# A change to a kernel

A Trainium2 kernel in raw Bass. Each change is traced through the code before it is run; then its result is given, and at the end why.

## The inputs

From the reference program:

~~~python
kernel_name = 'mk_conv_preact_d1_conv_nchw256_61aab5'
_drawn_inputs = setup_inputs
def setup_inputs(seed: int = 0):
    np.random.seed(seed)
    _w = jnp.asarray
    def _rec_inputs():
        import jax
        import jax.numpy as jnp
        _gk = jax.random.key(seed)
        x = -0.0002928 + 1 * jax.random.normal(jax.random.fold_in(_gk, 1), (4, 256, 64, 64), jnp.float32)
        return x
    x = _rec_inputs()
    def _L0_conv_setup():
        import jax, jax.numpy as jnp
        import numpy as np
        B, C, H, W = (4, 256, 64, 64)
        CQ = C // 4
        key = jax.random.key(seed)
        k1, k2, k3, k4, k5 = jax.random.split(key, 5)
        x = jax.random.normal(k1, (B, C, H, W), dtype=jnp.float32)
        Wq = jax.random.normal(k2, (CQ, C), dtype=jnp.float32) * (1.0 / np.sqrt(C))
        Wk = jax.random.normal(k3, (CQ, C), dtype=jnp.float32) * (1.0 / np.sqrt(C))
        Wv = jax.random.normal(k4, (C, C), dtype=jnp.float32) * (1.0 / np.sqrt(C))
        gamma = jax.random.normal(k5, (1,), dtype=jnp.float32)
        return {'x': x, 'Wq': Wq, 'Wk': Wk, 'Wv': Wv, 'gamma': gamma}
    _L0_conv_all = _L0_conv_setup()
    _L0_conv_in = {k: v for k, v in _L0_conv_all.items() if k in ('Wq', 'Wk', 'Wv', 'gamma', )}
    del _L0_conv_all
    return {
        "x": x,
        "L0_conv_Wq": _L0_conv_in["Wq"],
        "L0_conv_Wk": _L0_conv_in["Wk"],
        "L0_conv_Wv": _L0_conv_in["Wv"],
        "L0_conv_gamma": _L0_conv_in["gamma"],
    }
def setup_inputs(seed=0):
    import zlib
    import numpy as np
    out = dict(_drawn_inputs(seed))
    spreads = {}
    factors = {}
    for name, (base, spread) in spreads.items():
        noise = np.random.default_rng([zlib.crc32(name.encode()), seed]).standard_normal(out[name].shape)
        drawn = base * np.exp(spread * noise) if base else spread * noise
        out[name] = jnp.asarray(drawn.astype(out[name].dtype))
    for name, factor in factors.items():
        out[name] = (out[name] * factor).astype(out[name].dtype)
    return out
~~~

## The kernel

This version passes the check below. Lines that stand in the diff are not repeated here, as marked.

~~~python
import concourse.bass as bass
from concourse import mybir
from contextlib import ExitStack
def groupnorm_attention(nc, x, wqT, wkT, wvT, gamma, out):
    f32, f16, i32 = mybir.dt.float32, mybir.dt.float16, mybir.dt.int32
    ALU, ACT, AX = mybir.AluOpType, mybir.ActivationFunctionType, mybir.AxisListType
    BATCH, C, N = x.shape
    P = 128
    H = C // P
    CQ = wqT.shape[1]
# ... lines 11 to 16 stand in the diff
    VW = C + 2 + C
    VL0 = C + 2
# ... lines 19 to 30 stand in the diff
        def sb(name, shape, dt):
            return ctx.enter_context(nc.sbuf_tensor(name, shape, dt))
        def sem(name):
            return ctx.enter_context(nc.semaphore(name))
        F1 = sb("F1", [P, N], f16)
        F2 = sb("F2", [P, N], f16)
        G1 = sb("G1", [P, N], f16)
        G2 = sb("G2", [P, N], f16)
        FL = sb("FL", [CQ, N], f16)
        V = sb("V", [P, T * VW], f16)
        XH = sb("XH", [P, H, N], f16)
        XL = sb("XL", [P, H, N], f16)
        wqk = sb("wqk", [P, H, P], f32)
        wv = sb("wv", [P, H, C], f32)
        wqkh = sb("wqkh", [P, H, P], f16)
        wqkl = sb("wqkl", [P, H, P], f16)
        wvh = sb("wvh", [P, H, C], f16)
        wvl = sb("wvl", [P, H, C], f16)
        gam = sb("gam", [P, 1], f32)
        ident = sb("ident", [P, P], f32)
        ident16 = sb("ident16", [P, P], f16)
        PF = sb("PF", [P, RING, CH], f32)
        PH = sb("PH", [P, RING, CH], f16)
        PL = sb("PL", [P, RING, CH], f16)
# ... lines 55 to 64 stand in the diff
        rden = sb("rden", [P, MT], f32)
        stats = sb("stats", [P, H, NCH, 6], f32)
        mv = sb("mv", [P, H, 2], f32)
        cm = sb("cm", [P, 32], f32)
        cv = sb("cv", [P, 32], f32)
        tm = sb("tm", [P, NG, GN], f32)
        tv = sb("tv", [P, NG, GN], f32)
        gmean = sb("gmean", [P, NG], f32)
        gvar = sb("gvar", [P, NG], f32)
        gr = sb("gr", [P, NG], f32)
        gt = sb("gt", [P, NG], f32)
        bm = sb("bm", [P, NG, GN], f32)
        br = sb("br", [P, NG, GN], f32)
        nmean = sb("nmean", [P, 32], f32)
        nrstd = sb("nrstd", [P, 32], f32)
        rscale = sb("rscale", [P, H], f32)
        rbias = sb("rbias", [P, H], f32)
        O = ctx.enter_context(nc.psum_tensor("O", [P, MT, 512], f32))
        S = ctx.enter_context(nc.psum_tensor("S", [P, 2, 512], f32))
# ... lines 84 to 105 stand in the diff
        st_ready = sem("st_ready")
        st_bank_free = sem("st_bank_free")
        max_step = sem("max_step")
        mpair_ready = sem("mpair_ready")
        mrow_psum = sem("mrow_psum")
        mrow_ready = sem("mrow_ready")
        s_ready = sem("s_ready")
        exp_done = sem("exp_done")
        pl_ready = sem("pl_ready")
        o_ready = sem("o_ready")
        rden_ready = sem("rden_ready")
        osb_ready = sem("osb_ready")
        ot_ready = sem("ot_ready")
        res_ready = sem("res_ready")
        out_ready = sem("out_ready")
        block = ctx.enter_context(nc.Block())
        ds = bass.ds
        @block.sync
        def _(sp):
            for q in range(4):
                sp.dma_start(x0[:, :, q * N // 4:(q + 1) * N // 4],
                             xv[0, :, :, q * N // 4:(q + 1) * N // 4]).then_inc(x0_in[q], 16)
            sp.dma_start(wqk[:, :, 0:CQ], wqT.rearrange("(h p) q -> p h q", p=P)).then_inc(w_in, 16)
# ... lines 129 to 139 stand in the diff
                    cols = slice(half * N // 2, (half + 1) * N // 2)
# ... lines 141 to 157 stand in the diff
            pool.memset(F2[0:CQ, :], 0.0).then_inc(consts, 1)
            pool.memset(G2[0:CQ, :], 0.0).then_inc(consts, 1)
            pool.memset(V[:, :].rearrange("p (t w) -> p t w", w=VW)[:, :, C:C + 1], 1.0).then_inc(consts, 1)
            pool.memset(ident[:, :], 0.0).then_inc(consts, 1)
            pool.memset(ident16[:, :], 0.0).then_inc(consts, 1)
            pool.wait_ge(consts, 5)
            pool.memset(F2[0:2, :], 1.0).then_inc(consts, 1)
            pool.wait_ge(consts, 6)
            pool.memset(F2[0:1, :], ROWM).then_inc(consts, 1)
# ... lines 167 to 172 stand in the diff
            def transposed_scores(j, i, q, sigma, bank):
                pe.wait_ge(st_bank_free, sigma + 1)
                mm(ST[:, bank, :], G1[:, ds(j * CH + i * P, P)], F1[:, ds(q * CH, CH)],
                   start=True, stop=True).then_inc(st_ready, 1)
            def scores(j, t, bank):
                mm(S[:, bank, :], F1[:, ds(t * P, P)], G1[:, ds(j * CH, CH)], start=True, stop=False)
                mm(S[:, bank, :], F2[:, ds(t * P, P)], G2[:, ds(j * CH, CH)],
                   start=False, stop=True).then_inc(s_ready, 1)
            def weigh(t, slot, i, first=False, last=False):
                ph = PH[:, slot, i * P:(i + 1) * P]
                mm(O[:, i, 0:C + 1], ph, V[:, ds(t * VW, C + 1)], start=first, stop=False)
                mm(O[:, i, 0:C], ph, V[:, ds(t * VW + VL0, C)], start=False, stop=False)
                return mm(O[:, i, 0:C + 1], PL[:, slot, i * P:(i + 1) * P], V[:, ds(t * VW, C + 1)],
                          start=False, stop=last)
            def maxima_to_rows(c):
                pe.wait_ge(mpair_ready, c + 1)
                for i in range(MT):
                    m = mm(ST[0:2, 0, i * P:(i + 1) * P], mpair[:, i, :], ident16[:, :], start=True, stop=True)
                m.then_inc(mrow_psum, 1)
            def group(j, c, g, half, first=False, st=0):
                for k in range(GRP):
                    t = GRP * g + k
                    tau = c * T + t
                    pe.wait_ge(exp_done, tau + GRP - 1)
                    scores(j, t + GRP, k % 2)
# ... lines 198 to 203 stand in the diff
                                              (c + 1) * T + 2 * t + i // 2, i // 2)
                        if st == 1 and i == 1:
# ... lines 206 to 212 stand in the diff
                    group(j, c, 2 * p, 0, st=1 * more)
                    group(j, c, 2 * p + 1, 1, st=1 * more)
                for k in range(GRP):
                    t = T - RING + k
                    if more and k == 2:
                        maxima_to_rows(c + 1)
                    pe.wait_ge(exp_done, c * T + t + GRP - 1)
                    scores(j, t + GRP, k % 2)
                    pe.wait_ge(pl_ready, c * T + t + 1)
                    for i in range(MT):
                        weigh(t, k, i)
# ... lines 224 to 238 stand in the diff
                        m = nc.tensor.transpose(ST[:, h, i * P:(i + 1) * P], OSB[:, i, h * P:(h + 1) * P],
                                                ident[:, :])
                m.then_inc(ot_ready, 1)
            pe.wait_ge(consts, 9)
            pe.wait_ge(w_split, 2)
            with pe.Fori(0, BATCH) as b:
                with pe.Fori(0, NCH // MT) as r:
# ... lines 246 to 278 stand in the diff
                chunk(b, NCH - 1, False)
        @block.scalar
        def _(act):
            def exps(c, g, half, k):
                act.wait_ge(s_ready, c * T + GRP * g + k + 1)
# ... lines 284 to 290 stand in the diff
                with act.Fori(1, T // RING - 1) as p:
                    for k in range(GRP):
                        exps(c, 2 * p, 0, k)
                    for k in range(GRP):
                        exps(c, 2 * p + 1, 1, k)
                for k in range(GRP):
# ... lines 297 to 326 stand in the diff
                        n = ds(i * CH, CH)
# ... lines 328 to 345 stand in the diff
            def coefficients(n):
                base = n * COEF
                done = [0]
                def step(ins):
                    done[0] += 1
                    ins.then_inc(coef_step, 1)
                    dve.wait_ge(coef_step, base + done[0])
                for h in range(H):
                    last = ve.bn_aggr(mv[:, h, :], stats[:, h, :, :].rearrange("p a b -> p (a b)"))
                step(last)
                ve.tensor_copy(cm[:, 0:H], mv[:, :, 0])
                step(ve.tensor_copy(cv[:, 0:H], mv[:, :, 1]))
                flat = "p a b -> p (a b)"
                ve.transpose(tm[:, :, :].rearrange(flat), cm[:, :])
                step(ve.transpose(tv[:, :, :].rearrange(flat), cv[:, :]))
                step(ve.tensor_reduce(gmean[:, :], tm[:, :, :], axis=AX.X, op=ALU.add))
                step(ve.tensor_scalar(gmean[:, :], gmean[:, :], 1.0 / GN, None, ALU.mult))
                spread = gmean[:, :].unsqueeze(2).to_broadcast([P, NG, GN])
                ve.tensor_copy(bm[:, :, :], spread)
                step(ve.tensor_tensor(tm[:, :, :], tm[:, :, :], spread, ALU.subtract))
                step(ve.tensor_tensor(tm[:, :, :], tm[:, :, :], tm[:, :, :], ALU.mult))
                step(ve.tensor_tensor(tv[:, :, :], tv[:, :, :], tm[:, :, :], ALU.add))
                step(ve.tensor_reduce(gvar[:, :], tv[:, :, :], axis=AX.X, op=ALU.add))
                step(ve.tensor_scalar(gvar[:, :], gvar[:, :], 1.0 / GN, EPS, ALU.mult, ALU.add))
                step(ve.tensor_scalar(gt[:, :].bitcast(i32), gvar[:, :].bitcast(i32), 1, None,
                                      ALU.logical_shift_right))
                step(ve.tensor_scalar(gr[:, :].bitcast(i32), gt[:, :].bitcast(i32), -1.0, float(RSQRT_GUESS),
                                      ALU.mult, ALU.add))
                for _ in range(3):
                    step(ve.scalar_tensor_tensor(gt[:, :], gr[:, :], -0.5, gr[:, :], ALU.mult, ALU.mult))
                    step(ve.tensor_tensor(gt[:, :], gt[:, :], gvar[:, :], ALU.mult))
                    step(ve.scalar_tensor_tensor(gr[:, :], gt[:, :], 1.5, gr[:, :], ALU.add, ALU.mult))
                ve.transpose(nmean[:, :], bm[:, :, :].rearrange(flat))
# ... lines 379 to 396 stand in the diff
            def max_pair(c):
                dve.wait_ge(st_bank_free, 2 + (c + 1) * T)
                ve.tensor_reduce(mxc[:, :], mx[:, :, :], axis=AX.X, op=ALU.max).then_inc(max_step, 1)
                dve.wait_ge(max_step, 2 * c + 1)
                ve.tensor_scalar(mpair[:, :, 0], mxc[:, :], -1.0 / ROWM, None, ALU.mult).then_inc(max_step, 1)
                dve.wait_ge(max_step, 2 * c + 2)
                ve.scalar_tensor_tensor(mpair[:, :, 1], mpair[:, :, 0], -ROWM, mxc[:, :],
                                        ALU.mult, ALU.subtract).then_inc(mpair_ready, 1)
            def low_part(c, g, half, k):
# ... lines 406 to 412 stand in the diff
                        w = 2 * (GRP * g + k)
                        if more:
                            maxima(w % MT, w // MT, (c + 1) * T + w, 0)
                        low_part(c, g + 1, (g + 1) % 2, k)
                        if more:
                            maxima(w % MT + 1, w // MT, (c + 1) * T + w + 1, 1)
                with dve.Fori(1, T // RING - 1) as p:
                    for half in range(2):
                        g = 2 * p + half
                        for k in range(GRP):
                            if more:
                                maxima(k, g + 2, (c + 1) * T + RING + GRP * g + k, k % 2)
# ... lines 425 to 451 stand in the diff
                    ve.tensor_tensor(RES[:, h, :], ST[:, h, :], RES[:, h, :], ALU.add).then_inc(out_ready, 1)
            ve.memset(cm[:, :], 0.0).then_inc(st_bank_free, 1)
# ... lines 454 to 485 stand in the diff
                        n = ds(i * CH, CH)
                        dve.wait_ge(proj_hi, b * PROJ + i + 1)
# ... lines 488 to 510 stand in the diff
    from concourse.bass_utils import run_bass_kernel_spmd
    f32 = mybir.dt.float32
    x = np.ascontiguousarray(inputs["x"])
    b, c, hh, ww = x.shape
    arrays = {
        "x": x.reshape(b, c, hh * ww),
        "wqT": np.ascontiguousarray(np.transpose(inputs["L0_conv_Wq"])),
        "wkT": np.ascontiguousarray(np.transpose(inputs["L0_conv_Wk"])),
        "wvT": np.ascontiguousarray(np.transpose(inputs["L0_conv_Wv"])),
        "gamma": np.ascontiguousarray(np.broadcast_to(np.asarray(inputs["L0_conv_gamma"]).reshape(1, 1), (128, 1))),
    }
    nc = bacc.Bacc("TRN2", target_bir_lowering=False, num_devices=1)
    args = [nc.dram_tensor(n, a.shape, f32, kind="ExternalInput").ap() for n, a in arrays.items()]
    out = nc.dram_tensor("out", (b, c, hh * ww), f32, kind="ExternalOutput").ap()
    groupnorm_attention(nc, *args, out)
    r = run_bass_kernel_spmd(nc, [arrays], core_ids=[0])
    return r.results[0]["out"].reshape(b, c, hh, ww)
~~~

## The check

Each version is built for the chip and then run in the instruction-level simulator with its race detector on. The run must end, and the outputs must be finite and agree with the reference within bounds. A version can fail by a data race, a semaphore race, a deadlock, NaN or inf, wrong values, a read of memory that it has not written, or a refusal by the build. The simulator fills memory that was never written with NaN and refuses most reads of bytes that still belong to an earlier tile.

## Change 1, to the kernel above

~~~diff
--- before.py
+++ after.py
@@ -11,6 +11,8 @@
     CH = 512
     NCH = N // CH
     T = N // P
+    NPC = 4
+    PC = N // NPC
     MT = CH // P
     GRP = 4
     RING = 2 * GRP
@@ -19,12 +21,13 @@
     GN = 8
     NG = 32 // GN
     PROJ = NCH + T
+    VR = 3
     EPS = 1e-5
     SHIFT = 8.0
     ROWM = 64.0
     RSQRT_GUESS = 0x5F3759DF
     COEF = 22
-    assert 2 * CQ == P and C == H * P and T == 32 and NCH == 8
+    assert 2 * CQ == P and C == H * P and T == 32 and NCH == 8 and T == VR * NCH + 8
     xv = x.rearrange("b (h p) n -> b p h n", p=P)
     ov = out.rearrange("b (h p) n -> b p h n", p=P)
     with ExitStack() as ctx:
@@ -55,10 +58,9 @@
         OSB = sb("OSB", [P, MT, C], f32)
         RES = sb("RES", [P, H, CH], f32)
         x0 = sb("x0", [P, H, N], f32)
-        xin_norm = sb("xin_norm", [P, H, CH], f32)
-        xin_stat = sb("xin_stat", [P, H, CH], f32)
+        xin = sb("xin", [P, H, PC], f32)
         xin_res = sb("xin_res", [P, H, CH], f32)
-        XNF = sb("XNF", [P, H, CH], f32)
+        XNF = sb("XNF", [P, H, PC], f32)
         mx = sb("mx", [P, MT, NCH], f32)
         mxc = sb("mxc", [P, MT], f32)
         mpair = sb("mpair", [P, MT, 2], f16)
@@ -84,22 +86,21 @@
         ST = ctx.enter_context(nc.psum_tensor("ST", [P, 2, 512], f32))
         w_in = sem("w_in")
         x0_in = [sem(f"x0_in{i}") for i in range(4)]
-        x1_in = sem("x1_in")
-        norm_in = sem("norm_in")
-        stat_in = sem("stat_in")
+        xin_in = sem("xin_in")
         res_in = sem("res_in")
         fg_moved = [sem("fg_moved0"), sem("fg_moved1")]
         out_stored = sem("out_stored")
         consts = sem("consts")
         w_split = sem("w_split")
         w_hi = sem("w_hi")
-        x1_stats = sem("x1_stats")
-        stats_done = sem("stats_done")
+        xin_read = sem("xin_read")
+        res_coefs = sem("res_coefs")
         coef_step = sem("coef_step")
         coefs_ready = sem("coefs_ready")
+        x0_normal = sem("x0_normal")
         xn_ready = sem("xn_ready")
         xh_ready = sem("xh_ready")
-        xl_ready = sem("xl_ready")
+        xl_ready = [sem("xl_ready0"), sem("xl_ready1")]
         proj_ready = sem("proj_ready")
         proj_hi = sem("proj_hi")
         proj_bank_free = sem("proj_bank_free")
@@ -129,11 +130,6 @@
             sp.dma_start(wqk[:, :, CQ:P], wkT.rearrange("(h p) q -> p h q", p=P)).then_inc(w_in, 16)
             sp.dma_start(wv[:, :, :], wvT.rearrange("(h p) v -> p h v", p=P)).then_inc(w_in, 16)
             sp.dma_start(gam[:, :], gamma).then_inc(w_in, 16)
-            x1 = PF[:, :, :].rearrange("p r n -> p (r n)").rearrange("p (h n) -> p h n", h=H)
-            for half in range(2):
-                if half:
-                    sp.wait_ge(x1_stats, 1)
-                sp.dma_start(x1, xv[1, :, :, half * N // 2:(half + 1) * N // 2]).then_inc(x1_in, 16)
             with sp.Fori(0, BATCH) as b:
                 for half in range(2):
                     sp.wait_ge(proj_bank_free, b * PROJ + 4 + 4 * (half + 1))
@@ -141,17 +137,22 @@
                     sp.dma_start(F1[CQ:P, cols], FL[:, cols]).then_inc(fg_moved[half], 16)
                     sp.dma_start(F2[CQ:P, cols], F1[0:CQ, cols]).then_inc(fg_moved[half], 16)
                     sp.dma_start(G1[0:CQ, cols], G1[CQ:P, cols]).then_inc(fg_moved[half], 16)
-                with sp.Fori(0, NCH) as j:
-                    c = b * NCH + j
-                    col = ds(j * CH, CH)
-                    sp.wait_ge(res_ready, 2 * c + 1)
-                    sp.dma_start(xin_res[:, :, :], xv[b, :, :, col]).then_inc(res_in, 16)
-                    sp.wait_ge(xn_ready, c + NCH)
-                    sp.dma_start(xin_norm[:, :, :], xv[(b + 1) % BATCH, :, :, col]).then_inc(norm_in, 16)
-                    sp.wait_ge(stats_done, c + 1)
-                    sp.dma_start(xin_stat[:, :, :], xv[(b + 2) % BATCH, :, :, col]).then_inc(stat_in, 16)
-                    sp.wait_ge(out_ready, 2 * c + 3)
-                    sp.dma_start(ov[b, :, :, col], RES[:, :, :]).then_inc(out_stored, 16)
+                after = sp.snap((b + 1) % BATCH)
+                for norm in range(2):
+                    with sp.Fori(norm * NPC, (norm + 1) * NPC) as j:
+                        c = b * NCH + j
+                        sp.wait_ge(res_ready, 2 * c + 1)
+                        sp.dma_start(xin_res[:, :, :], xv[b, :, :, ds(j * CH, CH)]).then_inc(res_in, 16)
+                        if norm:
+                            sp.wait_ge(xin_read, b * NPC + NPC + 2)
+                            sp.wait_ge(xn_ready, b * NPC + j - NPC + 1)
+                        else:
+                            sp.wait_ge(xn_ready, b * NPC + 1)
+                            sp.wait_ge(xin_read, b * NPC + j + 2)
+                        sp.dma_start(xin[:, :, :],
+                                     xv[after, :, :, ds((j - norm * NPC) * PC, PC)]).then_inc(xin_in, 16)
+                        sp.wait_ge(out_ready, 2 * c + 3)
+                        sp.dma_start(ov[b, :, :, ds(j * CH, CH)], RES[:, :, :]).then_inc(out_stored, 16)
             sp.wait_ge(out_stored, 16 * BATCH * NCH + 1)
         @block.gpsimd
         def _(pool):
@@ -167,6 +168,10 @@
             for m in (ident, ident16):
                 pool.affine_select(out=m[:, :], in_=m[:, :], compare_op=ALU.not_equal, fill=1.0,
                                    base=0, pattern=[[-1, P]], channel_multiplier=1).then_inc(consts, 1)
+            for q in range(NPC):
+                pool.wait_ge(xh_ready, 2 * q + 2)
+                cols = slice(q * PC, (q + 1) * PC)
+                pool.tensor_tensor(XL[:, 1, cols], x0[:, 1, cols], XH[:, 1, cols], ALU.subtract).then_inc(xl_ready[1], 1)
         @block.tensor
         def _(pe):
             mm = nc.tensor.matmul
@@ -198,6 +203,8 @@
                     pe.wait_ge(pl_ready, tau + 1)
                     for i in range(MT):
                         weigh(t, half * GRP + k, i, first=first and k == 0)
+                        if first and st and k == 0 and i == 1:
+                            pe.wait_ge(out_ready, 2 * c + 1)
                         if st == 2 and i % 2:
                             w = 2 * k + i // 2
                             transposed_scores(j + 1, w % MT, 2 * g + w // MT,
@@ -206,7 +213,6 @@
                             transposed_scores(j + 1, k, g + 2, (c + 1) * T + RING + t, k % 2)
             def chunk(b, j, more):
                 c = b * NCH + j
-                pe.wait_ge(out_ready, 2 * c + 1)
                 group(j, c, 0, 0, first=True, st=2 * more)
                 group(j, c, 1, 1, st=2 * more)
                 with pe.Fori(1, T // RING - 1) as p:
@@ -224,15 +230,16 @@
                 if more:
                     pe.wait_ge(mrow_ready, c + 2)
                 for i in range(MT):
-                    if more:
-                        pe.wait_ge(exp_done, c * T + T + i - 1)
-                        scores(j + 1, i, i % 2)
                     for k in range(GRP):
                         t = T - GRP + k
                         if i == 0:
                             pe.wait_ge(pl_ready, c * T + t + 1)
                         w = weigh(t, GRP + k, i, last=k == GRP - 1)
                     w.then_inc(o_ready, 1)
+                    if more:
+                        pe.wait_ge(exp_done, c * T + T + i - 1)
+                        scores(j + 1, i, i % 2)
+                pe.wait_ge(out_ready, 2 * c + 1)
                 for i in range(MT):
                     pe.wait_ge(osb_ready, c * MT + i + 1)
                     for h in range(H):
@@ -246,33 +253,44 @@
                     for k in range(MT):
                         i = MT * r + k
                         n = ds(i * CH, CH)
-                        pe.wait_ge(xl_ready, b * NCH + i + 2)
+                        for h in range(H):
+                            pe.wait_ge(xl_ready[h], b * NPC + 2 * r + k // 2 + 1)
                         pe.wait_ge(proj_bank_free, b * PROJ + i + 1)
                         for h in range(H):
                             mm(O[:, k, :], wqkh[:, h, :], XH[:, h, n], start=h == 0, stop=False)
                             mm(O[:, k, :], wqkl[:, h, :], XH[:, h, n], start=False, stop=False)
                             m = mm(O[:, k, :], wqkh[:, h, :], XL[:, h, n], start=False, stop=h == H - 1)
                         m.then_inc(proj_ready, 1)
+                def values(i, k, lag):
+                    pe.wait_ge(proj_bank_free, b * PROJ + NCH + i + MT - lag + 1)
+                    for h in range(H):
+                        xh, xl = XH[:, h, ds(i * P, P)], XL[:, h, ds(i * P, P)]
+                        mm(O[:, k, 0:C], xh, wvh[:, h, :], start=h == 0, stop=False)
+                        mm(O[:, k, 0:C], xh, wvl[:, h, :], start=False, stop=False)
+                        m = mm(O[:, k, 0:C], xl, wvh[:, h, :], start=False, stop=h == H - 1)
+                    m.then_inc(proj_ready, 1)
                 for half in range(2):
                     with pe.Fori(half * NCH // 2, (half + 1) * NCH // 2) as r:
                         for k in range(MT):
-                            i = MT * r + k
-                            n = ds(i * P, P)
-                            pe.wait_ge(proj_bank_free, b * PROJ + NCH + i + 1)
-                            for h in range(H):
-                                mm(O[:, k, 0:C], XH[:, h, n], wvh[:, h, :], start=h == 0, stop=False)
-                                mm(O[:, k, 0:C], XH[:, h, n], wvl[:, h, :], start=False, stop=False)
-                                m = mm(O[:, k, 0:C], XL[:, h, n], wvh[:, h, :], start=False, stop=h == H - 1)
-                            m.then_inc(proj_ready, 1)
+                            if k < VR:
+                                values(VR * r + k, k, VR)
                             if k == 0:
                                 pe.wait_ge(out_ready, 2 * NCH * b + 1)
                                 pe.wait_ge(fg_moved[half], 48 * (b + 1))
-                            transposed_scores(0, k, r, b * NCH * T + i, k % 2)
+                            transposed_scores(0, k, r, b * NCH * T + MT * r + k, k % 2)
+                for i in range(4):
+                    values(VR * NCH + i, i, VR)
                 maxima_to_rows(b * NCH)
-                pe.wait_ge(mrow_ready, b * NCH + 1)
-                for k in range(GRP):
+                for k in range(GRP):
+                    if k % 2 == 0:
+                        values(VR * NCH + 4 + k, k, MT)
+                        values(VR * NCH + 5 + k, k + 1, MT)
+                    if k == 0:
+                        pe.wait_ge(mrow_ready, b * NCH + 1)
                     if k >= 2:
                         pe.wait_ge(exp_done, b * NCH * T + k - 1)
+                    if k == GRP - 1:
+                        pe.wait_ge(proj_bank_free, (b + 1) * PROJ + MT)
                     scores(0, k, k % 2)
                 with pe.Fori(0, NCH - 1) as j:
                     chunk(b, j, True)
@@ -284,7 +302,7 @@
                 slot = half * GRP + k
                 nc.scalar.activation(PH[:, slot, :], S[:, k % 2, :], ACT.Exp, bias=SHIFT)
                 nc.scalar.activation(PF[:, slot, :], S[:, k % 2, :], ACT.Exp, bias=SHIFT).then_inc(exp_done, 1)
-            def chunk(b, j, more):
+            def chunk(b, j, more, norm):
                 c = b * NCH + j
                 for k in range(GRP):
                     exps(c, 1, 1, k)
@@ -297,30 +315,33 @@
                     exps(c, NCH - 2, 0, k)
                 for k in range(GRP):
                     exps(c, NCH - 1, 1, k)
-                    if k == 1:
-                        act.wait_ge(coefs_ready, b + 2)
-                        act.wait_ge(res_in, 16 * (c + 1))
-                        act.wait_ge(out_stored, 16 * c + 1)
-                        for h in range(H):
-                            nc.scalar.activation(RES[:, h, :], xin_res[:, h, :], ACT.Identity,
-                                                 scale=rscale[:, h:h + 1], bias=rbias[:, h:h + 1]).then_inc(res_ready, 1)
-                    if k == 2:
-                        round_piece(j, NCH + c)
+                    if k < 2:
+                        if k == 0:
+                            act.wait_ge(res_coefs, b + 1)
+                            act.wait_ge(res_in, 16 * (c + 1))
+                            act.wait_ge(out_stored, 16 * c + 1)
+                        nc.scalar.activation(RES[:, k, :], xin_res[:, k, :], ACT.Identity,
+                                             scale=rscale[:, k:k + 1], bias=rbias[:, k:k + 1]).then_inc(res_ready, 1)
+                    elif norm:
+                        if k == 2:
+                            act.wait_ge(xn_ready, b * NPC + j - NPC + 2)
+                        nc.scalar.copy(XH[:, k - 2, ds((j - NPC) * PC, PC)], XNF[:, k - 2, :]).then_inc(xh_ready, 1)
                 if more:
                     act.wait_ge(mrow_psum, c + 2)
                     nc.scalar.copy(G2[0:2, ds((j + 1) * CH, CH)], ST[0:2, 0, :]).then_inc(mrow_ready, 1)
                     for k in range(GRP):
                         exps(c + 1, 0, 0, k)
-            def round_piece(j, n):
-                act.wait_ge(xn_ready, n + 1)
-                nc.scalar.copy(XH[:, :, ds(j * CH, CH)], XNF[:, :, :]).then_inc(xh_ready, 1)
             act.wait_ge(w_in, 64)
             nc.scalar.copy(wqkh[:, :, :], wqk[:, :, :])
             nc.scalar.copy(wvh[:, :, :], wv[:, :, :]).then_inc(w_hi, 1)
-            with act.Fori(0, NCH) as j:
-                round_piece(j, j)
-            act.wait_ge(coefs_ready, 1)
+            for q in range(NPC):
+                act.wait_ge(x0_normal, q + 1)
+                for h in range(H):
+                    nc.scalar.copy(XH[:, h, q * PC:(q + 1) * PC], x0[:, h, q * PC:(q + 1) * PC]).then_inc(xh_ready, 1)
             with act.Fori(0, BATCH) as b:
+                def round_values(i, k):
+                    act.wait_ge(proj_ready, b * PROJ + NCH + i + 1)
+                    nc.scalar.copy(V[:, ds(i * VW, C)], O[:, k, 0:C]).then_inc(proj_hi, 1)
                 with act.Fori(0, NCH // MT) as r:
                     for k in range(MT):
                         i = MT * r + k
@@ -328,18 +349,23 @@
                         act.wait_ge(proj_ready, b * PROJ + i + 1)
                         nc.scalar.copy(F1[0:CQ, n], O[0:CQ, k, :])
                         nc.scalar.copy(G1[CQ:P, n], O[CQ:P, k, :]).then_inc(proj_hi, 1)
-                with act.Fori(0, T // MT) as r:
-                    for k in range(MT):
-                        i = MT * r + k
-                        act.wait_ge(proj_ready, b * PROJ + NCH + i + 1)
-                        nc.scalar.copy(V[:, ds(i * VW, C)], O[:, k, 0:C]).then_inc(proj_hi, 1)
+                with act.Fori(0, NCH) as r:
+                    for k in range(VR):
+                        round_values(VR * r + k, k)
+                for i in range(4):
+                    round_values(VR * NCH + i, i)
                 act.wait_ge(mrow_psum, b * NCH + 1)
                 nc.scalar.copy(G2[0:2, 0:CH], ST[0:2, 0, :]).then_inc(mrow_ready, 1)
                 for k in range(GRP):
+                    if k % 2 == 0:
+                        round_values(VR * NCH + 4 + k, k)
+                        round_values(VR * NCH + 5 + k, k + 1)
                     exps(b * NCH, 0, 0, k)
-                with act.Fori(0, NCH - 1) as j:
-                    chunk(b, j, True)
-                chunk(b, NCH - 1, False)
+                with act.Fori(0, NPC) as j:
+                    chunk(b, j, True, False)
+                with act.Fori(NPC, NCH - 1) as j:
+                    chunk(b, j, True, True)
+                chunk(b, NCH - 1, False, True)
         @block.vector
         def _(dve):
             ve = nc.vector
@@ -379,18 +405,8 @@
                 step(ve.tensor_copy(br[:, :, :], gr[:, :].unsqueeze(2).to_broadcast([P, NG, GN])))
                 assert done[0] == COEF
                 ve.transpose(nrstd[:, :], br[:, :, :].rearrange(flat)).then_inc(coefs_ready, 1)
-            def normalise_piece(src, n):
-                dve.wait_ge(xl_ready, n + 1)
-                for h in range(H):
-                    last = ve.tensor_scalar(XNF[:, h, :], src(h), nmean[:, h:h + 1], nrstd[:, h:h + 1],
-                                            ALU.subtract, ALU.mult)
-                last.then_inc(xn_ready, 1)
-            def split_piece(j, n):
-                dve.wait_ge(xh_ready, n + 1)
-                for h in range(H):
-                    last = ve.tensor_tensor(XL[:, h, ds(j * CH, CH)], XNF[:, h, :], XH[:, h, ds(j * CH, CH)],
-                                            ALU.subtract)
-                last.then_inc(xl_ready, 1)
+            def normalise(dst, src, h):
+                return ve.tensor_scalar(dst, src, nmean[:, h:h + 1], nrstd[:, h:h + 1], ALU.subtract, ALU.mult)
             def maxima(i, q, sigma, bank):
                 dve.wait_ge(st_ready, sigma + 1)
                 ve.tensor_reduce(mx[:, i, ds(q, 1)], ST[:, bank, :], axis=AX.X, op=ALU.max).then_inc(st_bank_free, 1)
@@ -406,7 +422,7 @@
                 dve.wait_ge(exp_done, c * T + GRP * g + k + 1)
                 slot = half * GRP + k
                 ve.tensor_tensor(PL[:, slot, :], PF[:, slot, :], PH[:, slot, :], ALU.subtract).then_inc(pl_ready, 1)
-            def chunk(b, j, more):
+            def chunk(b, j, more, norm):
                 c = b * NCH + j
                 for g in range(2):
                     for k in range(GRP):
@@ -425,27 +441,35 @@
                             low_part(c, g + 1, 1 - half, k)
                 if more:
                     max_pair(c + 1)
-                dve.wait_ge(norm_in, 16 * (c + 1))
+                n = NPC * (b + 1) + j - NPC
                 for k in range(GRP):
                     low_part(c, NCH - 1, 1, k)
                     if k == 0:
+                        dve.wait_ge(xin_in, 16 * (c + 1))
+                    if k < 2 and not norm:
+                        for h in range(H):
+                            last = ve.bn_stats(stats[:, h, ds(2 * j + k, 1), :], xin[:, h, k * CH:(k + 1) * CH])
+                        if k == 1:
+                            last.then_inc(xin_read, 1)
+                    if k == 0 and norm:
                         dve.wait_ge(coefs_ready, b + 2)
-                        normalise_piece(lambda h: xin_norm[:, h, :], NCH + c)
-                    if k == 1:
-                        dve.wait_ge(stat_in, 16 * (c + 1))
+                        dve.wait_ge(xl_ready[1], n)
                         for h in range(H):
-                            last = ve.bn_stats(stats[:, h, ds(j, 1), :], xin_stat[:, h, :])
-                        last.then_inc(stats_done, 1)
-                    if k == 2:
-                        split_piece(j, NCH + c)
+                            last = normalise(XNF[:, h, :], xin[:, h, :], h)
+                        last.then_inc(xn_ready, 1)
                 for i in range(MT):
-                    if more:
-                        low_part(c + 1, 0, 0, i)
                     dve.wait_ge(o_ready, c * MT + i + 1)
                     ve.reciprocal(rden[:, i:i + 1], O[:, i, C:C + 1]).then_inc(rden_ready, 1)
                     dve.wait_ge(rden_ready, c * MT + i + 1)
                     ve.tensor_scalar(OSB[:, i, :], O[:, i, 0:C], rden[:, i:i + 1], gam[:, :],
                                      ALU.mult, ALU.mult).then_inc(osb_ready, 1)
+                    if more:
+                        low_part(c + 1, 0, 0, i)
+                    if norm and i < H:
+                        dve.wait_ge(xh_ready, 2 * n + i + 1)
+                        cols = ds((j - NPC) * PC, PC)
+                        ve.tensor_tensor(XL[:, i, cols], XNF[:, i, :], XH[:, i, cols],
+                                         ALU.subtract).then_inc(xl_ready[i], 1)
                 dve.wait_ge(res_ready, 2 * c + 3)
                 dve.wait_ge(ot_ready, c + 1)
                 for h in range(H):
@@ -454,32 +478,37 @@
             ve.memset(cv[:, :], 1.0).then_inc(st_bank_free, 1)
             for k in range(MT):
                 ve.memset(mpair[:, k, :], 0.0).then_inc(proj_bank_free, 1)
-            for k, credited in enumerate((xl_ready, out_ready, res_ready, out_stored)):
+            ve.memset(gmean[:, :], 0.0).then_inc(xn_ready, 1)
+            for k, credited in enumerate((xin_read, out_ready, res_ready, out_stored)):
                 ve.memset(rden[:, k:k + 1], 0.0).then_inc(credited, 1)
-            for q in range(4):
+            for q in range(NPC):
                 dve.wait_ge(x0_in[q], 16)
-                for a in range(q * NCH // 4, (q + 1) * NCH // 4):
+                for a in range(q * PC // CH, (q + 1) * PC // CH):
                     for h in range(H):
                         last = ve.bn_stats(stats[:, h, a, :], x0[:, h, a * CH:(a + 1) * CH])
-            last.then_inc(stats_done, 1)
-            dve.wait_ge(stats_done, 1)
+            last.then_inc(xin_read, 1)
+            dve.wait_ge(xin_read, 2)
             coefficients(0)
             dve.wait_ge(coefs_ready, 1)
-            dve.wait_ge(w_hi, 1)
-            ve.tensor_tensor(wqkl[:, :, :], wqk[:, :, :], wqkh[:, :, :], ALU.subtract).then_inc(w_split, 1)
-            ve.tensor_tensor(wvl[:, :, :], wv[:, :, :], wvh[:, :, :], ALU.subtract).then_inc(w_split, 1)
-            with dve.Fori(0, NCH) as j:
-                normalise_piece(lambda h: x0[:, h, ds(j * CH, CH)], j)
-                split_piece(j, j)
-            x1 = PF[:, :, :].rearrange("p r n -> p (r n)").rearrange("p (h n) -> p h n", h=H)
-            for half in range(2):
-                dve.wait_ge(x1_in, 16 * (half + 1))
-                for a in range(NCH // 2):
+            for q in range(NPC + 1):
+                if q < NPC:
                     for h in range(H):
-                        last = ve.bn_stats(stats[:, h, half * NCH // 2 + a, :], x1[:, h, a * CH:(a + 1) * CH])
-                last.then_inc(x1_stats, 1)
-            dve.wait_ge(x1_stats, 2)
+                        last = normalise(x0[:, h, q * PC:(q + 1) * PC], x0[:, h, q * PC:(q + 1) * PC], h)
+                    last.then_inc(x0_normal, 1)
+                if q > 0:
+                    dve.wait_ge(xh_ready, 2 * q)
+                    cols = slice((q - 1) * PC, q * PC)
+                    ve.tensor_tensor(XL[:, 0, cols], x0[:, 0, cols], XH[:, 0, cols],
+                                     ALU.subtract).then_inc(xl_ready[0], 1)
+                if q == 0:
+                    dve.wait_ge(w_hi, 1)
+                    ve.tensor_tensor(wqkl[:, :, :], wqk[:, :, :], wqkh[:, :, :], ALU.subtract).then_inc(w_split, 1)
+                    ve.tensor_tensor(wvl[:, :, :], wv[:, :, :], wvh[:, :, :], ALU.subtract).then_inc(w_split, 1)
             with dve.Fori(0, BATCH) as b:
+                def split_values(i, k):
+                    dve.wait_ge(proj_hi, b * PROJ + NCH + i + 1)
+                    ve.tensor_tensor(V[:, ds(i * VW + VL0, C)], O[:, k, 0:C], V[:, ds(i * VW, C)],
+                                     ALU.subtract).then_inc(proj_bank_free, 1)
                 with dve.Fori(0, NCH // MT) as r:
                     for k in range(MT):
                         i = MT * r + k
@@ -488,23 +517,29 @@
                         ve.tensor_tensor(FL[:, n], O[0:CQ, k, :], F1[0:CQ, n], ALU.subtract)
                         ve.tensor_tensor(G2[CQ:P, n], O[CQ:P, k, :], G1[CQ:P, n],
                                          ALU.subtract).then_inc(proj_bank_free, 1)
-                with dve.Fori(0, T // MT) as r:
+                with dve.Fori(0, NCH) as r:
                     for k in range(MT):
-                        i = MT * r + k
-                        dve.wait_ge(proj_hi, b * PROJ + NCH + i + 1)
-                        ve.tensor_tensor(V[:, ds(i * VW + VL0, C)], O[:, k, 0:C], V[:, ds(i * VW, C)],
-                                         ALU.subtract).then_inc(proj_bank_free, 1)
-                        maxima(k, r, b * NCH * T + i, k % 2)
+                        if k < VR:
+                            split_values(VR * r + k, k)
+                        maxima(k, r, b * NCH * T + MT * r + k, k % 2)
                 max_pair(b * NCH)
-                for k in range(GRP):
+                for i in range(4):
+                    split_values(VR * NCH + i, i)
+                for k in range(GRP):
+                    if k % 2 == 0:
+                        split_values(VR * NCH + 4 + k, k)
+                        split_values(VR * NCH + 5 + k, k + 1)
                     low_part(b * NCH, 0, 0, k)
-                dve.wait_ge(stats_done, b * NCH + 1)
+                dve.wait_ge(coefs_ready, b + 1)
                 ve.tensor_scalar(rscale[:, :], nrstd[:, 0:H], 1.0, None, ALU.add)
-                ve.scalar_tensor_tensor(rbias[:, :], nmean[:, 0:H], -1.0, nrstd[:, 0:H], ALU.mult, ALU.mult)
+                ve.scalar_tensor_tensor(rbias[:, :], nmean[:, 0:H], -1.0, nrstd[:, 0:H],
+                                        ALU.mult, ALU.mult).then_inc(res_coefs, 1)
+                with dve.Fori(0, NPC) as j:
+                    chunk(b, j, True, False)
                 coefficients(b + 1)
-                with dve.Fori(0, NCH - 1) as j:
-                    chunk(b, j, True)
-                chunk(b, NCH - 1, False)
+                with dve.Fori(NPC, NCH - 1) as j:
+                    chunk(b, j, True, True)
+                chunk(b, NCH - 1, False, True)
 def kernel(**inputs):
     import numpy as np
     import concourse.bacc as bacc
~~~

### Trace

1. The diff, hunk by hunk.
- Constants: NPC=4, PC=1024, VR=3; the assert reads 32 == 3*8+8.
- SBUF: xin_norm and xin_stat become one xin [P,2,1024]; XNF doubles.
- Semaphores: xin_in, xin_read, res_coefs, x0_normal are new; xl_ready becomes a pair; the stats ones go.
- SP: the x1 loads leave PF; xin carries statistics pieces for j 0..3 and normalising pieces for j 4..7.
- Pool: XL[:,1] for batch 0.
- PE: the out_ready wait moves; scores(j+1) follow weigh; value projections use three banks plus a tail.
- ACT: residual at k 0,1; XH at k 2,3; rounding reordered.
- DVE: in-place x0 normalising, the two phases, low_part after OSB, XL splits at i 0,1, coefficients mid-batch.

2. Space, in bytes per partition.
F1/F2/G1/G2 32768, FL 8192, V 32*514*2=32896, XH+XL 32768, weights 6144, gam and identities 772, PF+PH+PL 32768, OSB+RES 8192, x0 32768, xin+xin_res+XNF 20480. That is 207748. The small tensors add about 1680, giving about 209430. The Trainium skill gives 224 KiB less 16 KiB of scratch, about 208 KiB. About 3500 remain, enough for small alignment padding.

3. xin, first phase. Seeds: `(xin_read, out_ready, ...)` gives xin_read 1, and the x0 statistics make 2.
SP at b=0, j=0 waits xn_ready 1 (the gmean memset) and xin_read 2. At j=3 it waits 5, after three chunk increments. DVE waits `xin_in, 16 * (c + 1)`, and its second bn_stats pair increments xin_read. Indices 2j+k cover 0..7. Each DMA follows consumption of the previous one, so no two share xin_in in flight.

4. xin, second phase.
At j=4 SP waits xin_read 6 = 2+4 and xn_ready 1. At j=5 it waits xn_ready 2, given by the normalise of j=4. At b=1, j=0 it waits xn_ready 5 = 1+4. ACT at j=4 waits `b * NPC + j - NPC + 2` = 2, the first real normalise. The counts agree.

5. Does coefficients(b+1) read stats before bn_stats lands? No wait on xin_read stands there.
The bn_stats is at k=1 of j=3. Afterwards DVE issues `ve.reciprocal(...).then_inc(rden_ready, 1)` and waits for it. The Trainium skill describes VectorE's queue as strict FIFO, so that later instruction's completion follows the bn_stats. Closed by the rden_ready wait.

6. nmean/nrstd reuse.
coefficients(b+1) now overwrites them after chunk 3; rscale and rbias copied them earlier on DVE, after `dve.wait_ge(coefs_ready, b + 1)`. ACT reads rscale after res_coefs b+1. Overwriting rscale for the next batch follows DVE's res_ready wait for the last chunk. The normalise waits coefs_ready b+2, which coefficients(b+1) supplies.

7. XNF, XH, XL.
n at b=0, j=4 is 4. `dve.wait_ge(xl_ready[1], n)` needs Pool's four increments, so Pool and DVE increments of that semaphore cannot mix. At n=5 it needs the h=1 split of n=4, which waited xh_ready 10, after both ACT copies; XNF is then free. xh_ready starts at 8 from startup; splits wait 9 and 10.
PE for b=1 waits xl_ready 5 for columns 0..1023: chunk index 4r+k has piece 2r+k//2. Matching.
XH is overwritten only after ACT met proj_ready for value 31, PE's last reader. DVE's XL writes follow proj_hi in turn.

8. Startup.
DVE normalises x0 in place with identical input and output addresses. ACT waits x0_normal q+1, then increments xh_ready twice. Pool waits 2q+2 and DVE 2q for piece q-1: same counts. Pool's subtraction has SBUF operands only. No ring forms: ACT first needs w_in and signals w_hi before x0_normal.

9. PSUM O in the value projections.
Seeds are 4; Q/K frees bring 12. values(0) waits 10; bank 0's Q/K tile 4 was free at 9. values(3) waits 13, exactly the free of value 0. values(23) waits 33, value 20. Tail: values(24) waits 34, value 21; values(27), bank 3, waits 37, past Q/K tile 7's free at 12. values(28), lag 4, waits 37 = value 24; values(31) waits 40 = value 27.
At k=3 PE waits 44, all 40 frees plus the seeds, so V and O are settled before weigh.

10. Does that tail block?
PE values(27) needs value 24 split; DVE reaches it after max_pair, which needs only its own maxima. PE issues values 28 and 29 before the mrow wait; ACT copies G2 first, then rounds 28 and 29, then exps 0 and 1, then 30 and 31. DVE splits 28 and 29, runs low parts 0 and 1, then splits 30 and 31. PE has issued scores 0, 1, 2 and values 30, 31 before the final wait. No cycle. Increments of proj_ready, proj_hi and proj_bank_free all stay in i order.

11. The moved out_ready wait: can PE write ST while DVE still adds ST to RES?
The first ST write in a chunk with more=True is at k=0, i=1 (`st == 2 and i % 2`). The new wait stands just before it, in the same iteration. With more=False there is none until the transposes, which follow the second out_ready wait. O is free earlier through the osb_ready waits.

12. Chunk end reordered.
scores(j+1,i) wait exp_done cT+T+i-1, which frees bank i%2 of S. ACT then overwrites slots 0..3: PE has waited pl_ready and issued those weighs before issuing these scores, whose s_ready ACT waits for. PL is safe through s_ready and exp_done.
DVE at i needs o_ready, then low_part(c+1,0,0,i), which needs scores i, issued right after that o_ready. ACT has made both XH copies before exps(c+1), so the splits do not stall. G2 precedes scores by mrow_ready.

13. Residual.
ACT waits res_in 16(c+1) and out_stored 16c+1 before k=0; res_ready still rises by 2 per chunk. SP supplies both before waiting out_ready 2c+3. No circular wait.

14. `sp.snap((b + 1) % BATCH)` stays within 0..3; at b=3 it repeats batch 0, whose results go unused. How snap keeps bounds for an expression is not stated by the Trainium skill; nothing printed points to a refusal.

15. Weighing: no fault was found. The riskiest new access is the three-bank reuse of O, closed by `pe.wait_ge(proj_bank_free, b * PROJ + NCH + i + MT - lag + 1)`; next is stats without its own wait, closed by the rden_ready wait. Residual risk is the small SBUF margin and the snap. The forecast is a pass.

Verdict before the run: it passes the check (chance of passing: 83 in 100).

### Result

The version passed the check.

## Why change 1 passed

A near version failed with a data race:

~~~text
PsumBankConflict: PSUM bank conflict (core 0): PE WRITE(O) and the earlier DVE READ(O) both use PSUM bank 2, partitions 0-31, and nothing orders them: the earlier instruction is DVE instruction #153 and engine PE is only synchronized with DVE instructions through #151.
Prior Instruction I-3473 : DVE TensorTensor wait:S[proj_hi]>=R[DVE_tmp_3470] out=[dt.float16@V_set+15678:[[16448, 128], [1, 256]]] in=[dt.float32@O_set+1024:[[2048, 128], [1, 256]], dt.float16@V_set+15420:[[16448, 128], [1, 256]]] op=AluOpType.subtract  update:S[proj_bank_free]++1
[cut]
~~~

From that version to this one:

~~~diff
--- before.py
+++ after.py
@@ -290,4 +290,6 @@
                     if k >= 2:
                         pe.wait_ge(exp_done, b * NCH * T + k - 1)
+                    if k == GRP - 1:
+                        pe.wait_ge(proj_bank_free, (b + 1) * PROJ + MT)
                     scores(0, k, k % 2)
                 with pe.Fori(0, NCH - 1) as j:
~~~

The fragile place is the end of the value tail. Values 28 to 31 sit in O banks 0 to 3, and `weigh` soon overwrites those banks. In DVE order come splits 28 and 29, `low_part` 0, `low_part` 1, then splits 30 and 31. The first `weigh` waits `pl_ready` at `tau + 1`, which `low_part` 0 alone meets, and `exp_done` 3, which only ACT raises. Neither covers splits 30 and 31.

The near version showed this. Its DVE read is of `O_set+1024`, bank 2, with V at 15420 = 30*514, so it is split 30. PE is known to be synchronized only through #151, likely `low_part` 0, two instructions before #153. The PE write is likely `weigh` with i = 2; the message does not name it.

The added `pe.wait_ge(proj_bank_free, (b + 1) * PROJ + MT)` waits for 44 at b = 0: 4 seeds, 8 Q/K frees and 32 value splits. It stands before `scores(0, 3, 1)`, hence before every `weigh`. It cannot block, because PE has already issued values 30 and 31 and scores 0 to 2, all that DVE and ACT need to finish those splits. The rule comes from the message and the Trainium skill's PSUM page: two engines on one bank and quadrant must be ordered.

On a chip. No chip run of this version is shown, and a pass in the simulator leaves that open.

The trace in hindsight. Step 9 decided it: "At k=3 PE waits 44, all 40 frees plus the seeds, so V and O are settled before weigh", and step 10 showed that this wait does not block. Step 15 ranked the three-bank lag wait as the riskiest instead, though the near version broke at the tail. Step 14 rested on unprinted behaviour of `snap`, and step 2 on unstated padding; the pass settles both for the build and the simulator.

When an accumulator's banks are handed from one phase to the next and the old phase's evacuations are interleaved with the new phase's work, check that the new phase's first write to each bank waits for that bank's last evacuation, not merely for an earlier instruction of the evacuating engine.
